# A change to a kernel

A Trainium2 kernel in raw Bass. Each change is traced through the code before it is run; then its result is given, and at the end why.

## The kernel

This version passes the check below. Parts that the changes do not touch are left out, as marked.

~~~python
from contextlib import ExitStack
import concourse.bass as bass
from concourse import mybir
FP32 = mybir.dt.float32
BF16 = mybir.dt.bfloat16
I32 = mybir.dt.int32
U32 = mybir.dt.uint32
ALU = mybir.AluOpType
ACT = mybir.ActivationFunctionType
AX = mybir.AxisListType
P = 128
D = 256
H = 16
# ... lines 14 to 16 left out
DC = D // P
# ... lines 18 to 20 left out
RING = 4
UNROLL = 2 * RING
EPS = 1e-5
SCALE = float(DH) ** -0.5
# ... lines 25 to 34 left out
def build(nc, x, ctx, mask, g_xattn, g_ffn, f8_kernel, in_scale, kernel_scale, f8_bias,
          wq, bq, wk, bk, wv, bv, wo, bo, w_tern, gamma, beta, out):
    NB = x.shape[0]
    x_d = x.rearrange("b s d -> s b d")
# ... lines 39 to 44 left out
    with stack:
        def sb(name, shape, dt):
            return stack.enter_context(nc.sbuf_tensor(name, shape, dt))
        def ps(name, shape, dt):
            return stack.enter_context(nc.psum_tensor(name, shape, dt))
        def sem(name):
            return stack.enter_context(nc.semaphore(name))
        X = sb("X", [P, NB * D], FP32)
        identf = sb("identf", [P, P], FP32)
        ident = sb("ident", [P, P], BF16)
        gate = sb("gate", [P, 4], FP32)
        scales = sb("scales", [P, 4], FP32)
        inv_sk = sb("inv_sk", [P, 1], FP32)
        f8_bias_bc = sb("f8_bias_bc", [P, D], BF16)
        f8_w = sb("f8_w", [P, DC, D], BF16)
# ... lines 60 to 68 left out
        eps_col = sb("eps_col", [P, 2], FP32)
        zeros = sb("zeros", [P, D], BF16)
        stat4 = sb("stat4", [P, NB, 2], FP32)
        rstd4 = sb("rstd4", [P, NB], FP32)
        absmax = sb("absmax", [P, NB], FP32)
        QK = [sb(f"QK{n}", [P, G, 2, HG * DH], FP32) for n in range(RING)]
        parts = [sb(f"parts{n}", [P, G * 2 * HG, BLK, DH], BF16) for n in range(2)]
        stk = [sb(f"stk{n}", [P, 2, H, P], BF16) for n in range(2)]
        rest = sb("rest", [P, 2 * D], FP32)
        V = [sb(f"V{n}", [P, H, VW], FP32) for n in range(RING)]
# ... lines 79 to 82 left out
        a_probs = [stk[0][:, n, :, :].rearrange("p h t -> p (h t)").bitcast(FP32)
                   .rearrange("p (h t) -> p h t", h=H // 2) for n in range(2)]
        spare = stk[1][:, :, :, :].rearrange("p w h t -> p (w h t)").bitcast(FP32)
        a_t, a_e = spare[:, 0:2 * D], spare[:, 2 * D:4 * D]
        a_ctx = [spare[:, (4 + n) * D:(5 + n) * D] for n in range(RING)]
        a_xn = [rest[:, n * D:(n + 1) * D] for n in range(2)]
# ... lines 89 to 95 stand in the diff
        stat = [sb(f"stat{n}", [P, 2], FP32) for n in range(RING)]
        rstd = [sb(f"rstd{n}", [P, 2], FP32) for n in range(RING)]
        stat_f = [sb(f"stat_f{n}", [P, 2], FP32) for n in range(2)]
        rstd_f = [sb(f"rstd_f{n}", [P, 2], FP32) for n in range(2)]
        nmax = sb("nmax", [P, H], FP32)
        shift = sb("shift", [P, 2 * H], BF16)
        shift_T = sb("shift_T", [2 * H, P], BF16)
        rden = sb("rden", [P, H], FP32)
        attn = sb("attn", [P, D], FP32)
# ... lines 105 to 111 stand in the diff
        ff_qT = ff_qT2[:, 0:DC, :]
        heads_eo = sb("heads_eo", [P, 2], FP32)
        a_stat = sb("a_stat", [P, 2, 4, 2], FP32)
        a_rstd = sb("a_rstd", [P, 2, 4], FP32)
# ... lines 116 to 121 stand in the diff
        attn_nT = in_T[:, 0:DC, :]
        c_x = [stk[0][:, :, :, :].rearrange("p w h t -> p (w h t)").bitcast(FP32)[:, n * 2 * D:(n + 1) * 2 * D]
               for n in range(RING)]
        c_f = [stk[1][:, 0, n * 8:(n + 1) * 8, :].rearrange("p h t -> p (h t)").bitcast(FP32)
# ... lines 126 to 131 left out
        mask_b = [f8_w[:, n // 2, n % 2 * P:(n % 2 + 1) * P] for n in range(RING)]
        mask_T = [f8_bias_bc[:, n * P:(n + 1) * P] for n in range(2)]
# ... lines 134 to 140 left out
        bank_m = ps("bank_m", [P, 512], FP32)
        bank_tb = [b[:, :].bitcast(BF16) for b in bank_t]
# ... lines 143 to 159 left out
        pool_own = sem("pool_own")
        vec_own = sem("vec_own")
        x_in = [sem(f"x_in{n}") for n in range(UNROLL)]
        ctx_in = [sem(f"ctx_in{n}") for n in range(RING)]
        mask_in = [sem(f"mask_in{n}") for n in range(2)]
        stats_made = sem("stats_made")
        rstd_made = sem("rstd_made")
        xn_made = sem("xn_made")
# ... lines 168 to 171 left out
        v_made = sem("v_made")
# ... lines 173 to 176 left out
        max_read = sem("max_read")
        shift_made = sem("shift_made")
        shift_Td = sem("shift_Td")
        shift_out = sem("shift_out")
        shift_in = sem("shift_in")
        scores = sem("scores")
        probs_made = sem("probs_made")
        attn_made = sem("attn_made")
        attn_out = sem("attn_out")
        attn_back = sem("attn_back")
        attn_read = sem("attn_read")
        fstats_made = sem("fstats_made")
# ... lines 189 to 194 stand in the diff
        attn_x = sem("attn_x")
        x_added = sem("x_added")
        fq_made = sem("fq_made")
        fq_T = sem("fq_T")
        fq_out = sem("fq_out")
        fy_made = sem("fy_made")
# ... lines 201 to 230 left out
        def part(n, b, which=None):
# ... lines 232 to 238 left out
        def steps(run, lo, hi, first, last, engine, close=lambda: None):
# ... lines 240 to 244 left out
            with engine.Fori(first, last - UNROLL + 1, UNROLL) as i:
                for k in range(UNROLL):
# ... lines 247 to 250 left out
        def steps_a(run, engine, close=lambda: None):
            def outside(i):
                run(i, i % UNROLL, lambda off: 0 <= i + off < NB)
                close()
            for i in range(A_LO, A_FIRST):
                outside(i)
            with engine.Fori(A_FIRST, A_LAST - UNROLL + 1, UNROLL) as i:
                for k in range(UNROLL):
                    run(i + k, (A_FIRST + k) % UNROLL, lambda off: True)
# ... lines 260 to 266 stand in the diff
                return X[:, b * D:(b + 1) * D]
            return X[:, bass.ds(b * D, D)]
        def xs2(b):
            if isinstance(b, int):
                return X[:, b * D:(b + 2) * D]
            return X[:, bass.ds(b * D, 2 * D)]
        def at(t, b):
            return t[:, b, :] if isinstance(b, int) else t[:, bass.ds(b, 1), :].rearrange("p o n -> p (o n)")
# ... lines 275 to 281 left out
        def steps_c(run, lo, hi, first, last, engine, close=lambda: None):
            def outside(i):
                run(i, i % RING, lambda off: 0 <= i + off < NB // 2)
# ... lines 285 to 297 left out
        def _(sp):
            for tile, src in ((gate[:, 0:2], rows(g_xattn)), (gate[:, 2:4], rows(g_ffn)),
                              (scales[:, 0:1], rows(in_scale)), (scales[:, 1:2], rows(kernel_scale)),
                              (f8_bias_bc[:, :], rows(f8_bias)),
                              (f8_w[:, :, :], f8_kernel.rearrange("(c p) n -> p c n", p=P)),
# ... lines 303 to 307 left out
                sp.dma_start(tile, src).then_inc(consts_in, 16)
            for n, w in enumerate((wq, wk, wv, wo, w_tern)):
                sp.dma_start(X[:, (NB - 10 + 2 * n) * D:(NB - 8 + 2 * n) * D].rearrange("p (c n) -> p c n", c=DC),
                             w.rearrange("(c p) n -> p c n", p=P)).then_inc(weights_in, 16)
            def step_a(i, k, live):
                if live(3):
                    if live(-1):
                        sp.wait_ge(slot_used, 1)
# ... lines 316 to 323 stand in the diff
            with sp.Fori(A_FIRST, A_LAST - UNROLL + 1, UNROLL) as i:
                for k in range(UNROLL):
                    step_a(i + k, (A_FIRST + k) % UNROLL, lambda off: True)
            for i in range(A_LAST, A_HI):
                step_a(i, i % UNROLL, lambda off, i=i: 0 <= i + off < NB)
            sp.drain().then_inc(pass_ends[0], 1)
            sp.wait_ge(pass_ends[0], 5)
            def step_b(i, k, live):
                if live(4):
                    if live(2):
                        sp.wait_ge(ctx_used, 1)
                        sp.sem_inc(ctx_used, -1)
                    s = k % 2
                    sp.dma_start(ctx_t[s], at(ctx_d, i + 4)).then_inc(ctx_in[s], 16)
                    if live(2):
                        sp.wait_ge(mask_used, 1)
                        sp.sem_inc(mask_used, -1)
                    sp.dma_start(mask_t[k % 2], at(mask_d, i + 4)).then_inc(mask_in[k % 2], 16)
                if live(0):
                    sp.wait_ge(shift_out, 1)
                    sp.sem_inc(shift_out, -1)
                    sp.dma_start(stk[k % 2][SHIFT_ROW:SHIFT_ROW + 2, 0, :, :], shift_T[:, :]).then_inc(shift_in, 16)
            steps(step_b, B_LO, B_HI, B_FIRST, B_LAST, sp)
            sp.drain().then_inc(pass_ends[1], 1)
            sp.wait_ge(pass_ends[1], 5)
            def step_c(i, k):
                sp.wait_ge(x_done, 1)
                sp.sem_inc(x_done, -1)
                sp.dma_start(at2(out_d, 2 * i), at2(x_view, 2 * i)).then_inc(stored[k], 16)
            with sp.Fori(0, NB // 2 - RING + 1, RING) as i:
                for k in range(RING):
                    step_c(i + k, k)
            for k in range(RING):
                sp.wait_ge(stored[k], 16 * (NB // 2 // RING))
        @block.gpsimd
        def _(pool):
            own = [0]
            def mine(ins):
                own[0] += 1
                ins.then_inc(pool_own, 1)
# ... lines 364 to 370 stand in the diff
            mine(nc.gpsimd.memset(ident[:, :], 0.0))
            mine(nc.gpsimd.memset(identf[:, :], 0.0))
            settle()
            for m in (ident, identf):
                nc.gpsimd.affine_select(out=m[:, :], in_=m[:, :], compare_op=ALU.not_equal, fill=1.0, base=0,
                                        pattern=[[-1, P]], channel_multiplier=1).then_inc(ident_made, 1)
            mine(nc.gpsimd.memset(eps_col[:, 0:1], EPS))
            mine(nc.gpsimd.memset(eps_col[:, 1:2], -0.5))
            mine(nc.gpsimd.memset(zeros[:, :], 0.0))
            mine(nc.gpsimd.memset(zero_col[:, :], 0.0))
            mine(nc.gpsimd.memset(sh, 0.0))
# ... lines 382 to 385 left out
            def inverse_root(dst, tmp, var):
                mine(nc.gpsimd.tensor_tensor(tmp, var, eps_col[:, 0:1], ALU.add))
                settle()
                return nc.gpsimd.tensor_tensor(dst, tmp, eps_col[:, 1:2], ALU.pow)
            def split_parts(k2, k4):
                pool.wait_ge(high_made, 1)
                pool.sem_inc(high_made, -1)
                nc.gpsimd.tensor_tensor(rest[:, :].rearrange("p (h d) -> p h d", d=DH),
                                        QK[k4][:, :, :, :].rearrange("p g w (h d) -> p (g w h) d", d=DH),
                                        part(k2, 0), ALU.subtract).then_inc(rest_made, 1)
            def split_low(k2):
                pool.wait_ge(mid_made, 1)
                pool.sem_inc(mid_made, -1)
                nc.gpsimd.tensor_tensor(part(k2, 2), rest[:, :].rearrange("p (h d) -> p h d", d=DH),
# ... lines 400 to 412 stand in the diff
                    pool.sem_inc(in_out, -1)
# ... lines 414 to 419 stand in the diff
                        mine(v_ins)
                        settle()
                        pool.sem_inc(v_made, 1)
# ... lines 423 to 447 stand in the diff
            pool.wait_ge(pass_ends[0], 5)
            def step_b(i, k, live):
                if live(-3):
                    pool.wait_ge(fstats_made, 1)
# ... lines 452 to 454 left out
                if live(3):
                    pool.wait_ge(stats_made, 1)
                    pool.sem_inc(stats_made, -1)
                    s = (k + 3) % RING
                    inverse_root(rstd[s][:, 0:1], rstd[s][:, 1:2], stat[s][:, 1:2]).then_inc(rstd_made, 1)
                if live(-4):
                    pool.wait_ge(last_normed, 1)
                    pool.sem_inc(last_normed, -1)
                    mine(nc.gpsimd.tensor_tensor(ff_t[:, :], ff_t[:, :], gamma_bc[:, :], ALU.mult))
                    settle()
                    nc.gpsimd.tensor_tensor(ff_t[:, :], ff_t[:, :], beta_bc[:, :], ALU.add).then_inc(last_scaled, 1)
# ... lines 466 to 473 left out
            pool.drain().then_inc(pass_ends[1], 1)
            pool.wait_ge(pass_ends[1], 5)
            def step_c(k):
                pool.wait_ge(fq_out, 1)
                pool.sem_inc(fq_out, -1)
                nc.gpsimd.tensor_scalar(c_qT[k % 2].rearrange("p c b t -> p (c b t)"),
                                        c_f[k % 2].rearrange("p c b t -> p (c b t)"), ROUND, ROUND,
                                        ALU.add, ALU.subtract).then_inc(fq_made, 1)
# ... lines 482 to 485 left out
        def _(act):
            act.wait_ge(consts_in, 16 * 16)
            nc.scalar.activation(gate[:, :], gate[:, :], ACT.Tanh).then_inc(gates_made, 1)
# ... lines 489 to 495 left out
            def copy_stack(k2, g, bank=None):
                act.wait_ge(stack_T, g + 1)
                bank = g % 2 if bank is None else bank
                nc.scalar.activation(stk[k2][:, :, g * HG:(g + 1) * HG, :].rearrange("p w h t -> p w (h t)"),
                                     bank_tb[bank].rearrange("p (w n) -> p w n", w=2), ACT.Copy).then_inc(stack_out, 1)
            def exp_group(g):
                act.wait_ge(scores, g + 1)
                nc.scalar.activation(probs[g % 2][:, :, :], bank_exp[g % 2][:, :, :], ACT.Exp,
                                     scale=SCALE).then_inc(probs_made, 1)
            def copy_shift():
                act.wait_ge(shift_Td, 1)
                act.sem_inc(shift_Td, -1)
                nc.scalar.activation(shift_T[:, :], bank_xb[0][0:2 * H, 0:P], ACT.Copy).then_inc(shift_out, 1)
            def copy_attn():
                act.wait_ge(attn_made, 1)
                act.sem_inc(attn_made, -1)
                nc.scalar.activation(attn_T[:, :, :].rearrange("p g t -> p (g t)"), bank_o[:, :], ACT.Copy)\
                  .then_inc(attn_out, 1)
            def high(k2, k4):
                nc.scalar.activation(part(k2, 0), QK[k4][:, :, :, :].rearrange("p g w (h d) -> p (g w h) d", d=DH),
                                     ACT.Copy).then_inc(high_made, 1)
            def mid(k2):
                act.wait_ge(rest_made, 1)
                act.sem_inc(rest_made, -1)
                nc.scalar.activation(part(k2, 1), rest[:, :].rearrange("p (h d) -> p h d", d=DH), ACT.Copy)\
                  .then_inc(mid_made, 1)
            def exp_pair_of(n):
                act.wait_ge(scores, 1)
                act.sem_inc(scores, -1)
                nc.scalar.activation(a_probs[n], exp_pair[:, :, :, :].rearrange("p i h t -> p (i h) t"), ACT.Exp,
                                     scale=SCALE).then_inc(probs_made, 1)
            def normed(dst, b, s, n):
                return nc.scalar.activation(dst, xs(b), ACT.Identity, bias=a_shift[:, s, n:n + 1],
# ... lines 529 to 567 stand in the diff
            act.wait_ge(pass_ends[0], 5)
            def step_b(i, k, live):
                if live(2):
                    act.wait_ge(in_Td, 1)
                    act.sem_inc(in_Td, -1)
                    nc.scalar.activation(in_T[:, :, :].rearrange("p c t -> p (c t)"), bank_t[1][:, :], ACT.Copy)\
# ... lines 574 to 588 left out
                if live(-2):
                    act.wait_ge(cn_T, 1)
                    act.sem_inc(cn_T, -1)
                    nc.scalar.activation(attn_nT.rearrange("p c t -> p (c t)"), bank_m[:, 0:D],
                                         ACT.Copy).then_inc(cn_out, 1)
# ... lines 594 to 597 left out
                if live(0):
# ... lines 599 to 601 left out
                    nc.scalar.activation(mask_T[k % 2], bank_xb[1][:, 0:P], ACT.Copy).then_inc(mask_out, 1)
# ... lines 603 to 610 left out
            act.drain().then_inc(pass_ends[1], 1)
            act.wait_ge(pass_ends[1], 5)
            def step_c(i, k, live):
                if live(2):
                    nc.scalar.activation(c_x[(k + 2) % RING][:, 0:D], xs(2 * i + 4), ACT.Identity,
                                         bias=col(c_shift, 2 * i + 4), scale=col(rstd4, 2 * i + 4))                      .then_inc(c_centred, 1)
                if live(0):
                    act.wait_ge(fq_T, 1)
                    act.sem_inc(fq_T, -1)
                    for c in range(DC):
                        last = nc.scalar.activation(c_f[k % 2][:, c, :, :],
                                                    bank_t[k % 2][:, :].rearrange("p (b c t) -> p c b t", b=2, c=DC)[:, c],
                                                    ACT.Identity, bias=gb_T[:, 1, c:c + 1], scale=gb_T[:, 0, c:c + 1])
                    last.then_inc(fq_out, 1)
            steps_c(step_c, -2, NB // 2, C_FIRST, C_LAST, act)
        @block.vector
        def _(vec):
            own = [0]
            def mine(ins):
                own[0] += 1
                ins.then_inc(vec_own, 1)
                return own[0]
# ... lines 633 to 639 stand in the diff
            v = nc.vector
            mine(v.memset(ones, 1.0))
            mine(v.memset(a_stat[:, :, :, :], 1.0))
            mine(v.memset(bank_o[:, :], 0.0))
            vec.wait_ge(consts_in, 16 * 16)
            mine(v.reciprocal(scales[:, 2:3], scales[:, 0:1]))
            mine(v.reciprocal(inv_sk[:, :], scales[:, 1:2]))
            mine(v.tensor_tensor(scales[:, 3:4], scales[:, 0:1], scales[:, 1:2], ALU.mult))
            settle()
            mine(v.tensor_scalar(scales[:, 3:4], scales[:, 3:4], 1.0 / (F8_UP * F8_DOWN), None, ALU.mult))
# ... lines 650 to 680 left out
            v.reduce_sum(nmax[:, 0:1], absw, AX.X).then_inc(tern_sum, 1)
# ... lines 682 to 695 left out
            v.tensor_tensor(wt, above, below, ALU.subtract).then_inc(tern_sum, 1)
# ... lines 697 to 705 left out
            v.tensor_tensor(alpha[:, :], alpha[:, :], gate[:, 3:4], ALU.mult).then_inc(setup_done, 1)
            hand_back()
            def normed(dst, b, mean, rs):
                return v.tensor_scalar(dst, xs(b), mean, rs, ALU.subtract, ALU.mult)
# ... lines 710 to 721 left out
            def max_group(g):
                vec.wait_ge(max_scores, g + 1)
                last = v.tensor_reduce(nmax[:, g * HG:(g + 1) * HG], bank_max[g % 2][:, :, :], axis=AX.X,
                                       op=ALU.max, negate=True)
                if g < G - 2:
                    last.then_inc(max_read, 1)
                else:
                    mine(last)
            def shift_high():
                vec.sem_inc(max_scores, -G)
                settle()
                return mine(v.tensor_copy(shift[:, 0:H], nmax[:, :]))
            def shift_low(n_hi):
                settle(n_hi)
                v.tensor_tensor(shift[:, H:2 * H], nmax[:, :], shift[:, 0:H], ALU.subtract).then_inc(shift_made, 1)
            bank_oh = bank_o[:, :].rearrange("p (h c) -> p h c", h=H)
            def attn_normed():
                return v.tensor_tensor(attn[:, :].rearrange("p (h d) -> p h d", d=DH), bank_oh[:, :, 0:DH],
# ... lines 740 to 801 stand in the diff
                                         ALU.mult))
                    settle()
                    mine(v.tensor_scalar(a_e.bitcast(U32), a_t.bitcast(U32), EXPONENT, None, ALU.bitwise_and))
                    settle()
                    v.tensor_scalar(a_e, a_e, F8_LEAST, F8_ROUND, ALU.max, ALU.mult).then_inc(grid_made, 1)
            steps_a(step_a, vec, hand_back)
            vec.drain().then_inc(pass_ends[0], 1)
# ... lines 809 to 816 left out
            def step_b(i, k, live):
# ... lines 818 to 835 left out
                if live(-3):
                    settle(n_bnf)
                    v.bn_aggr(stat_f[nxt][:, :], st6f[:, :]).then_inc(fstats_made, 1)
# ... lines 839 to 842 left out
                if live(3):
                    n_bn = mine(v.bn_stats(st6[:, :], xs(i + 3)))
                if live(-2):
                    settle(n_rden)
                    attn_normed().then_inc(cn_made, 1)
                if live(3):
                    settle(n_bn)
                    v.bn_aggr(stat[s3][:, :], st6[:, :]).then_inc(stats_made, 1)
                if live(-4):
# ... lines 852 to 857 left out
                    normed(ff_t[:, :], i - 4, stat_f[here][:, 0:1], rstd_f[here][:, 0:1]).then_inc(last_normed, 1)
# ... lines 859 to 881 left out
                if live(0):
                    max_group(3)
                    n_hi = shift_high()
                if live(2):
                    vec.wait_ge(v_proj, 1)
                    vec.sem_inc(v_proj, -1)
                    v.tensor_tensor(V[s2][:, :, 0:DH], bank_t[1][:, 0:D].rearrange("p (h d) -> p h d", d=DH),
                                    bv_bc[:, :].rearrange("p (h d) -> p h d", d=DH), ALU.add).then_inc(qkv_read, 1)
# ... lines 890 to 894 left out
                if live(3):
                    vec.wait_ge(rstd_made, 1)
                    vec.sem_inc(rstd_made, -1)
                    normed(xn, i + 3, stat[s3][:, 0:1], rstd[s3][:, 0:1]).then_inc(xn_made, 1)
# ... lines 899 to 903 left out
                if live(1):
                    vec.wait_ge(last_T, 1)
                    vec.sem_inc(last_T, -1)
                    v.tensor_copy(stk[nxt][:, :, (G - 1) * HG:, :].rearrange("p w h t -> p w (h t)"),
                                  bank_tb[1].rearrange("p (w n) -> p w n", w=2)).then_inc(last_out, 1)
# ... lines 909 to 916 left out
            v.tensor_reduce(nmax[:, 0:1], absmax[:, :], axis=AX.X, op=ALU.max).then_inc(scale_in, 1)
# ... lines 918 to 928 left out
            vec.drain().then_inc(pass_ends[1], 1)
            vec.wait_ge(pass_ends[1], 5)
            def c_step(i, k, live):
                if live(-1):
                    vec.wait_ge(fy_made, 1)
                    vec.sem_inc(fy_made, -1)
                    v.scalar_tensor_tensor(xs_pair(2 * i - 2), bank_y[(k + 3) % RING],
                                           nmax[:, 4:5], xs_pair(2 * i - 2), ALU.mult, ALU.add).then_inc(x_done, 1)
                if live(2):
                    v.tensor_scalar(c_x[(k + 2) % RING][:, D:2 * D], xs(2 * i + 5), col(rstd4, 2 * i + 5),
                                    col(c_shift, 2 * i + 5), ALU.mult, ALU.add).then_inc(c_centred_v, 1)
            steps_c(c_step, -2, NB // 2 + 1, C_FIRST, C_LAST, vec)
        @block.tensor
        def _(pe):
            pe.wait_ge(ident_made, 2)
            pe.wait_ge(weights_in, 16 * 5)
            mm = nc.tensor.matmul
# ... lines 946 to 958 left out
            mm(bank_m[:, 0:1], ones, nmax[:, 0:1], start=True, stop=True).then_inc(tern_tot, 1)
            pe.wait_ge(tern_sum, 2)
            mm(bank_m[:, 1:3], ones, nmax[:, 3:5], start=True, stop=True).then_inc(tern_tot, 1)
# ... lines 962 to 964 left out
            def max_group(k2, g, masked=None):
                if g >= 2:
                    pe.wait_ge(max_read, g - 1)
# ... lines 968 to 976 left out
            def exp_group(k2, g, masked=None):
                if g >= 2:
                    pe.wait_ge(probs_made, g - 1)
# ... lines 980 to 988 left out
            def weigh_group(k4, g):
                pe.wait_ge(probs_made, g + 1)
# ... lines 991 to 994 left out
                if g == G - 1:
                    last.then_inc(attn_made, 1)
            def stack_group(k2, g, bank, copied, signal=stack_T):
                if copied:
                    pe.wait_ge(stack_out, copied)
                for w in range(2):
                    for j in range(HG):
                        n = w * HG + j
                        last = nc.tensor.transpose(
                            bank_tb[bank][:, n * P:(n + 1) * P],
                            parts[k2][:, (g * 2 + w) * HG + j, :, :].rearrange("p b d -> p (b d)"), ident[:, :])
                last.then_inc(signal, 1)
            def shift_transpose():
                pe.wait_ge(shift_made, 1)
                pe.sem_inc(shift_made, -1)
                pe.wait_ge(max_read, G - 2)
                pe.sem_inc(max_read, -(G - 2))
                nc.tensor.transpose(bank_xb[0][0:2 * H, 0:P], shift[:, :], ident[:, :]).then_inc(shift_Td, 1)
            def attn_transpose():
                pe.wait_ge(attn_out, 1)
                pe.sem_inc(attn_out, -1)
# ... lines 1016 to 1027 stand in the diff
                            last = mm(max_pair[:, r % 2, 2 * c:2 * c + 2, :], U[now][32 * r:32 * r + 32, c, :],
                                      UM[now][32 * r:32 * r + 32, DC + c, :, :],
                                      start=True, stop=True, skip_group_check=True)
                        if c == DC - 1:
                            last.then_inc(max_scores, 1)
                    if before is not None:
                        for r in (hi, hi + 1):
                            last = mm(exp_pair[:, r % 2, 2 * c:2 * c + 2, :], U[before][32 * r:32 * r + 32, DC + c, :],
                                      UM[before][32 * r:32 * r + 32, c, :, :],
                                      start=False, stop=True, skip_group_check=True)
                        if c == DC - 1:
                            last.then_inc(scores, 1)
            def weigh_pair(k4, n):
                pe.wait_ge(probs_made, 1)
                pe.sem_inc(probs_made, -1)
                for c in range(DC):
                    for j in range(HG):
                        r, e = 2 * n + j // 2, j % 2
                        last = mm(bank_o[32 * j:32 * j + VW, (2 * c + n) * P:(2 * c + n + 1) * P],
                                  V[k4][:, 8 * c + 2 * r + e, :], a_probs[n][:, r % 2 * HG + 2 * c + e, :],
                                  start=True, stop=True)
# ... lines 1049 to 1065 stand in the diff
                    pe.sem_inc(xn_made, -1)
                    pe.wait_ge(ctx_in[s], 16)
                    pe.sem_inc(ctx_in[s], -16)
                    for n in range(2 * DC):
                        src = (a_xn[(k + 1) % 2], a_ctx[s])[n // DC]
# ... lines 1071 to 1112 stand in the diff
            def step_b(i, k, live):
                here, nxt, last4 = k % 2, (k + 1) % 2, (k + 3) % RING
                if live(0):
                    pe.wait_ge(last_out, 1)
                    pe.sem_inc(last_out, -1)
                if live(2):
                    s = k % 2
                    pe.wait_ge(xn_made, 1)
                    pe.sem_inc(xn_made, -1)
# ... lines 1122 to 1203 left out
                if live(-1):
                    weigh_group(last4, 3)
                    pe.sem_inc(probs_made, -G)
            steps(step_b, B_LO, B_HI, B_FIRST, B_LAST, pe)
            pe.drain().then_inc(pass_ends[1], 1)
            pe.wait_ge(pass_ends[1], 5)
            def step_c(i, k, live):
# ... lines 1211 to 1219 left out
                if live(0):
                    pe.wait_ge(fq_made, 1)
                    pe.sem_inc(fq_made, -1)
# ... lines 1223 to 1226 left out
                    last.then_inc(fy_made, 1)
# ... lines 1228 to 1247 left out
~~~

## The check

Each version is built for the chip and then run in the instruction-level simulator with its race detector on. The run must end, and the outputs must be finite and agree with the reference within bounds. A version can fail by a data race, a semaphore race, a deadlock, NaN or inf, wrong values, a read of memory that it has not written, or a refusal by the build. The simulator fills memory that was never written with NaN and refuses most reads of bytes that still belong to an earlier tile.

## Change 1, to the kernel above

~~~diff
--- before.py
+++ after.py
@@ -89,7 +89,7 @@
         probs_b = [t[:, :, :].rearrange("p h t -> p (h t)").bitcast(BF16) for t in probs]
         sh = probs_b[0][:, 0:4 * P]
         ones_b = probs_b[0][:, 4 * P:5 * P]
-        sh_T = probs_b[1][:, 0:4 * P]
+        sh_T = [probs_b[1][:, n * 4 * P:(n + 1) * 4 * P] for n in range(2)]
         attn_T = sb("attn_T", [P, G, P], FP32)
         st6 = sb("st6", [P, 6], FP32)
         st6f = sb("st6f", [P, 6], FP32)
@@ -105,7 +105,7 @@
         ff_xy = sb("ff_xy", [P, 2, D], BF16)
         ff_t = sb("ff_t", [P, D], FP32)
         ff_e = sb("ff_e", [P, D], FP32)
-        a_y = ff_t[:, :].bitcast(BF16).rearrange("p (b n) -> p b n", b=2)
+        a_y = [t[:, :].bitcast(BF16).rearrange("p (b n) -> p b n", b=2) for t in (ff_t, ff_e)]
         ff_qq = sb("ff_qq", [P, 2, D], BF16)
         ff_q = [ff_qq[:, n, :] for n in range(2)]
         ff_qT2 = sb("ff_qT2", [P, 2 * DC, P], BF16)
@@ -116,6 +116,7 @@
         a_shift = sb("a_shift", [P, 2, 4], FP32)
         a_var = sb("a_var", [P, 4], FP32)
         zero_col = sb("zero_col", [P, 1], FP32)
+        a_nmax = sb("a_nmax", [P, 2, H], FP32)
         xn = ff_xy[:, :, :].rearrange("p c n -> p (c n)").bitcast(FP32)
         ctx_t = [QK[2][:, :, :, :].rearrange("p g w n -> p (g w n)")[:, n * D:(n + 1) * D] for n in range(2)]
         in_T = QK[3][:, :, :, :].rearrange("p g w n -> p g (w n)")
@@ -189,6 +190,9 @@
         frstd_made = sem("frstd_made")
         grid_made = sem("grid_made")
         norm_made = sem("norm_made")
+        stats_read = sem("stats_read")
+        y_used = sem("y_used")
+        fq_used = sem("fq_used")
         fx_made = sem("fx_made")
         m_made = sem("m_made")
         y_out = sem("y_out")
@@ -260,7 +264,7 @@
                 close()
             for i in range(A_LAST, A_HI):
                 outside(i)
-        A_LO, A_HI, A_FIRST, A_LAST = -6, NB + 5, 6, 6 + (NB - 12) // UNROLL * UNROLL
+        A_LO, A_HI, A_FIRST, A_LAST = -7, NB + 9, 12, 12 + (NB - 20) // UNROLL * UNROLL
         B_LO, B_HI, B_FIRST, B_LAST = -4, NB + 4, 4, 4 + (NB - 8) // UNROLL * UNROLL
         def xs(b):
             if isinstance(b, int):
@@ -316,8 +320,8 @@
                         sp.sem_inc(slot_used, -1)
                     s = (k + 3) % RING
                     sp.dma_start(a_ctx[s], at(ctx_d, i + 3)).then_inc(ctx_in[s], 16)
-                if live(6):
-                    sp.dma_start(xs(i + 6), at(x_d, i + 6)).then_inc(x_in[(k + 6) % UNROLL], 16)
+                if live(7):
+                    sp.dma_start(xs(i + 7), at(x_d, i + 7)).then_inc(x_in[(k + 7) % UNROLL], 16)
             for i in range(A_LO, A_FIRST):
                 step_a(i, i % UNROLL, lambda off, i=i: 0 <= i + off < NB)
             sp.wait_ge(tern_made, 1)
@@ -364,7 +368,8 @@
             def settle():
                 pool.wait_ge(pool_own, own[0])
             def hand_back():
-                mine(pool.drain())
+                if not own[0]:
+                    return
                 pool.wait_ge(pool_own, own[0])
                 pool.sem_inc(pool_own, -own[0])
                 own[0] = 0
@@ -400,13 +405,21 @@
                                         part(k2, 1), ALU.subtract).then_inc(low_made, 1)
             def step_a(i, k, live):
                 odd = k % 2 == 1
-                if odd and live(-5):
-                    pool.wait_ge(grid_made, 1)
-                    pool.sem_inc(grid_made, -1)
-                    mine(nc.gpsimd.tensor_tensor(a_t, a_t, a_e, ALU.add))
+                if odd and (live(3) or live(-5)):
+                    s = k // 2 % 2
+                    pool.wait_ge(stats_made, 1)
+                    pool.sem_inc(stats_made, -1)
+                    mine(nc.gpsimd.tensor_tensor(a_var[:, :], a_stat[:, s, :, 1],
+                                                 eps_col[:, 0:1].broadcast_to([P, 4]), ALU.add))
+                    mine(nc.gpsimd.tensor_tensor(a_shift[:, s, :], zero_col[:, 0:1].broadcast_to([P, 4]),
+                                                 a_stat[:, s, :, 0], ALU.subtract))
                     settle()
-                    nc.gpsimd.tensor_tensor(ff_qq[:, :, :].rearrange("p b n -> p (b n)"), a_t, a_e, ALU.subtract)\
-                      .then_inc(fq_made, 1)
+                    pool.sem_inc(stats_read, 1)
+                    mine(nc.gpsimd.tensor_tensor(a_rstd[:, s, :], a_var[:, :],
+                                                 eps_col[:, 1:2].broadcast_to([P, 4]), ALU.pow))
+                    settle()
+                    nc.gpsimd.tensor_tensor(a_shift[:, s, :], a_shift[:, s, :], a_rstd[:, s, :], ALU.mult)\
+                      .then_inc(norm_made, 1)
                 if live(1):
                     s = (k + 1) % RING
                     pool.wait_ge(in_out, 1)
@@ -414,6 +427,11 @@
                     mine(nc.gpsimd.tensor_scalar(UM[s][:, :, 0, :], U[s], heads_eo[:, 0:1], 0.0, ALU.mult, ALU.add))
                     nc.gpsimd.tensor_scalar(UM[s][:, :, 1, :], U[s], heads_eo[:, 1:2], 0.0, ALU.mult, ALU.add)\
                       .then_inc(m_made, 1)
+                if live(-3):
+                    pool.wait_ge(attn_x, 1)
+                    pool.sem_inc(attn_x, -1)
+                    nc.gpsimd.tensor_tensor(xs(i - 3), xs(i - 3), attn[:, :], ALU.add).then_inc(x_added, 1)
+                if live(1):
                     v_ins = nc.gpsimd.tensor_scalar(V[s][:, :, 0:DH], a_ctx[s].rearrange("p (h d) -> p h d", d=DH),
                                                     gate[:, 0:1], 0.0, ALU.mult, ALU.add)
                     if live(5):
@@ -423,25 +441,16 @@
                         pool.sem_inc(slot_used, 1)
                     else:
                         v_ins.then_inc(v_made, 1)
-                if live(-2):
-                    pool.wait_ge(attn_x, 1)
-                    pool.sem_inc(attn_x, -1)
-                    pool.sem_inc(attn_read, 1)
-                    nc.gpsimd.tensor_tensor(xs(i - 2), xs(i - 2), attn[:, :], ALU.add).then_inc(x_added, 1)
-                if odd and (live(3) or live(-3)):
-                    s = k // 2 % 2
-                    pool.wait_ge(stats_made, 1)
-                    pool.sem_inc(stats_made, -1)
-                    mine(nc.gpsimd.tensor_tensor(a_var[:, :], a_stat[:, s, :, 1],
-                                                 eps_col[:, 0:1].broadcast_to([P, 4]), ALU.add))
-                    mine(nc.gpsimd.tensor_tensor(a_shift[:, s, :], zero_col[:, 0:1].broadcast_to([P, 4]),
-                                                 a_stat[:, s, :, 0], ALU.subtract))
+                if not odd and live(-6):
+                    pool.wait_ge(grid_made, 1)
+                    pool.sem_inc(grid_made, -1)
+                    mine(nc.gpsimd.tensor_tensor(a_t, a_t, a_e, ALU.add))
                     settle()
-                    mine(nc.gpsimd.tensor_tensor(a_rstd[:, s, :], a_var[:, :],
-                                                 eps_col[:, 1:2].broadcast_to([P, 4]), ALU.pow))
-                    settle()
-                    nc.gpsimd.tensor_tensor(a_shift[:, s, :], a_shift[:, s, :], a_rstd[:, s, :], ALU.mult)\
-                      .then_inc(norm_made, 1)
+                    if live(-8):
+                        pool.wait_ge(fq_used, 1)
+                        pool.sem_inc(fq_used, -1)
+                    nc.gpsimd.tensor_tensor(ff_qq[:, :, :].rearrange("p b n -> p (b n)"), a_t, a_e, ALU.subtract)\
+                      .then_inc(fq_made, 1)
             hand_back()
             steps_a(step_a, pool, hand_back)
             pool.drain().then_inc(pass_ends[0], 1)
@@ -529,39 +538,43 @@
                                             scale=a_rstd[:, s, n:n + 1])
             def step_a(i, k, live):
                 odd = k % 2 == 1
-                if live(-1):
-                    act.wait_ge(shift_Td, 1)
-                    act.sem_inc(shift_Td, -1)
-                    nc.scalar.activation(sh_T, bank_tb[1][:, 0:4 * P], ACT.Copy).then_inc(shift_out, 1)
+                if live(-2):
+                    exp_pair_of(1)
                 if live(1):
                     act.wait_ge(in_Td, 1)
                     act.sem_inc(in_Td, -1)
                     nc.scalar.activation(U[(k + 1) % RING].rearrange("p c t -> p (c t)"), bank_t[0][:, :], ACT.Copy)\
                       .then_inc(in_out, 1)
                 if live(-1):
-                    exp_pair_of(1)
+                    act.wait_ge(shift_Td, 1)
+                    act.sem_inc(shift_Td, -1)
+                    nc.scalar.activation(sh_T[(k + 1) % 2], bank_tb[1][:, 0:4 * P], ACT.Copy).then_inc(shift_out, 1)
+                if not odd and live(-8):
+                    if live(-12):
+                        act.wait_ge(y_used, 1)
+                        act.sem_inc(y_used, -1)
+                    act.wait_ge(fy_made, 1)
+                    act.sem_inc(fy_made, -1)
+                    nc.scalar.activation(a_y[k // 2 % 2].rearrange("p b n -> p (b n)"), bank_m[:, :], ACT.Copy,
+                                         scale=scales[:, 3:4]).then_inc(y_out, 1)
+                if odd and (live(3) or live(-5)):
+                    act.wait_ge(norm_made, 1)
+                    act.sem_inc(norm_made, -1)
                 if odd and live(-5):
+                    normed(ff_xy[:, 0, :], i - 5, k // 2 % 2, 0)
+                    normed(ff_xy[:, 1, :], i - 4, k // 2 % 2, 1).then_inc(fx_made, 1)
+                if not odd and live(2):
+                    for n in range(2):
+                        normed(a_xn[n], i + 2 + n, (k // 2 + 1) % 2, 2 + n).then_inc(xn_made, 1)
+                if live(-2):
+                    exp_pair_of(0)
+                if odd and live(-7):
                     act.wait_ge(fq_T, 1)
                     act.sem_inc(fq_T, -1)
+                    act.sem_inc(fq_used, 1)
                     nc.scalar.activation(ff_qT2[:, :, :].rearrange("p c t -> p (c t)"), bank_tb[1][:, 4 * P:8 * P],
                                          ACT.Copy, scale=F8_UP).then_inc(fq_out, 1)
-                if not odd and (live(2) or live(-4)):
-                    act.wait_ge(norm_made, 1)
-                    act.sem_inc(norm_made, -1)
-                s = (k // 2 + 1) % 2
-                if live(2):
-                    normed(a_xn[k % 2], i + 2, s, 2 + k % 2).then_inc(xn_made, 1)
-                if not odd and live(-4):
-                    normed(ff_xy[:, 0, :], i - 4, s, 0)
-                    normed(ff_xy[:, 1, :], i - 3, s, 1).then_inc(fx_made, 1)
-                if live(-1):
-                    exp_pair_of(0)
-                if odd and live(-5):
-                    act.wait_ge(fy_made, 1)
-                    act.sem_inc(fy_made, -1)
-                    nc.scalar.activation(a_y.rearrange("p b n -> p (b n)"), bank_m[:, :], ACT.Copy,
-                                         scale=scales[:, 3:4]).then_inc(y_out, 1)
-                if live(-1):
+                if live(-2):
                     copy_attn()
             steps_a(step_a, act)
             act.drain().then_inc(pass_ends[0], 1)
@@ -633,7 +646,8 @@
             def settle(n=None):
                 vec.wait_ge(vec_own, own[0] if n is None else n)
             def hand_back():
-                mine(vec.drain())
+                if not own[0]:
+                    return
                 vec.wait_ge(vec_own, own[0])
                 vec.sem_inc(vec_own, -own[0])
                 own[0] = 0
@@ -740,62 +754,76 @@
                                        rden[:, :].rearrange("p (h o) -> p h o", o=1).broadcast_to([P, H, DH]),
                                        ALU.mult)
             sh_v = sh.rearrange("p (b i r) -> p i b r", b=4, i=4)
-            def max_pair_of(n):
+            def max_pair_of(n, k2):
                 vec.wait_ge(max_scores, 1)
                 vec.sem_inc(max_scores, -1)
-                return v.tensor_reduce(nmax[:, n * H // 2:(n + 1) * H // 2],
+                return v.tensor_reduce(a_nmax[:, k2, n * H // 2:(n + 1) * H // 2],
                                        max_pair[:, :, :, :].rearrange("p i h t -> p (i h) t"), axis=AX.X,
                                        op=ALU.max, negate=True)
             def step_a(i, k, live):
                 odd = k % 2 == 1
-                s = k // 2 % 2
-                if live(0):
-                    max_pair_of(0).then_inc(max_read, 1)
-                if live(-2):
+                s, n = (k + 1) // 2 % 2, (k + 1) % 2
+                if live(0):
+                    max_pair_of(0, k % 2).then_inc(max_read, 1)
+                if live(-3):
                     vec.wait_ge(attn_back, 1)
                     vec.sem_inc(attn_back, -1)
                     n_rden = mine(v.reciprocal(rden[:, :], bank_oh[:, :, DH]))
-                if live(4):
-                    vec.wait_ge(x_in[(k + 4) % UNROLL], 16)
-                    vec.sem_inc(x_in[(k + 4) % UNROLL], -16)
-                    n_bn = mine(v.bn_stats(st6[:, :], xs(i + 4)))
-                if live(-2):
+                if live(5):
+                    vec.wait_ge(x_in[(k + 5) % UNROLL], 16)
+                    vec.sem_inc(x_in[(k + 5) % UNROLL], -16)
+                    n_bn = mine(v.bn_stats(st6[:, :], xs(i + 5)))
+                if live(-3):
                     settle(n_rden)
-                    attn_normed().then_inc(attn_x, 1)
-                if live(4):
+                    attn_normed().then_inc(attn_read, 1)
+                if odd and (live(5) or live(-3)) and (live(1) or live(-7)):
+                    vec.wait_ge(stats_read, 1)
+                    vec.sem_inc(stats_read, -1)
+                if live(5):
                     settle(n_bn)
-                    mine(v.bn_aggr(a_stat[:, s, 2 + k % 2, :], st6[:, :]))
-                if not odd and live(-6):
+                    last = v.bn_aggr(a_stat[:, s, 2 + n, :], st6[:, :])
+                    if live(-3):
+                        last.then_inc(attn_x, 1)
+                    else:
+                        mine(last)
+                elif live(-3):
+                    mine(v.drain())
+                    settle()
+                    vec.sem_inc(attn_x, 1)
+                if live(0):
+                    n_max = mine(max_pair_of(1, k % 2))
+                    settle(n_max)
+                    vec.sem_inc(max_read, 1)
+                    n_hi = mine(v.tensor_copy(sh_v[:, :, :, 0], a_nmax[:, k % 2, :].rearrange("p (i b) -> p i b", i=4)))
+                y = a_y[(k // 2 + 1) % 2]
+                if not odd and live(-10):
                     vec.wait_ge(y_out, 1)
                     vec.sem_inc(y_out, -1)
-                    n_y = mine(v.tensor_tensor(a_y, a_y, f8_bias_bc[:, :].rearrange("p (b n) -> p b n", b=1)
+                    n_y = mine(v.tensor_tensor(y, y, f8_bias_bc[:, :].rearrange("p (b n) -> p b n", b=1)
                                                .broadcast_to([P, 2, D]), ALU.add))
-                    settle(n_y)
-                    mine(v.scalar_tensor_tensor(xs2(i - 6), a_y.rearrange("p b n -> p (b n)"), gate[:, 2:3],
-                                                xs2(i - 6), ALU.mult, ALU.add))
-                if live(0):
-                    n_max = mine(max_pair_of(1))
-                    settle(n_max)
-                    n_hi = mine(v.tensor_copy(sh_v[:, :, :, 0], nmax[:, :].rearrange("p (i b) -> p i b", i=4)))
-                if live(-2):
+                if live(-3):
                     vec.wait_ge(x_added, 1)
                     vec.sem_inc(x_added, -1)
-                    n_bn = mine(v.bn_stats(st6f[:, :], xs(i - 2)))
+                    n_bn = mine(v.bn_stats(st6f[:, :], xs(i - 3)))
+                if not odd and live(-10):
+                    settle(n_y)
+                    v.scalar_tensor_tensor(xs2(i - 10), y.rearrange("p b n -> p (b n)"), gate[:, 2:3],
+                                           xs2(i - 10), ALU.mult, ALU.add).then_inc(y_used, 1)
                 if live(0):
                     settle(n_hi)
-                    v.tensor_tensor(sh_v[:, :, :, 1], nmax[:, :].rearrange("p (i b) -> p i b", i=4),
+                    v.tensor_tensor(sh_v[:, :, :, 1], a_nmax[:, k % 2, :].rearrange("p (i b) -> p i b", i=4),
                                     sh_v[:, :, :, 0], ALU.subtract).then_inc(shift_made, 1)
-                if live(-2):
+                if live(-3):
                     settle(n_bn)
-                    last = v.bn_aggr(a_stat[:, s, k % 2, :], st6f[:, :])
+                    last = v.bn_aggr(a_stat[:, s, n, :], st6f[:, :])
                     if odd:
+                        mine(last)
+                    else:
                         last.then_inc(stats_made, 1)
-                    else:
-                        mine(last)
-                elif odd and live(4):
+                elif not odd and live(5):
                     settle()
                     vec.sem_inc(stats_made, 1)
-                if not odd and live(-4):
+                if odd and live(-5):
                     vec.wait_ge(fx_made, 1)
                     vec.sem_inc(fx_made, -1)
                     mine(v.tensor_scalar(a_t, ff_xy[:, :, :].rearrange("p b n -> p (b n)"), scales[:, 2:3], None,
@@ -1016,12 +1044,12 @@
                 for g in range(G):
                     last = nc.tensor.transpose(bank_o[:, g * P:(g + 1) * P], attn_T[:, g, :], identf[:, :])
                 last.then_inc(attn_back, 1)
-            def fill(n, now, before):
+            def fill(n, now, before, ring):
                 lo, hi = 2 * n, 2 * (1 - n)
                 if before is not None:
                     for r in (hi, hi + 1):
                         mm(exp_pair[:, r % 2, :, :], ones_b[32 * r:32 * r + 32, :],
-                           sh_T[32 * r:32 * r + 32, :], start=True, stop=False, skip_group_check=True)
+                           sh_T[ring][32 * r:32 * r + 32, :], start=True, stop=False, skip_group_check=True)
                 for c in range(DC):
                     if now is not None:
                         for r in (lo, lo + 1):
@@ -1049,17 +1077,17 @@
                 return last
             def step_a(i, k, live):
                 odd = k % 2 == 1
-                now, last4 = k % RING, (k + 3) % RING
+                now = k % RING if live(0) else None
+                before = (k + 2) % RING if live(-2) else None
                 if live(0):
                     pe.wait_ge(m_made, 1)
                     pe.sem_inc(m_made, -1)
                 if live(-1):
-                    pe.wait_ge(shift_made, 1)
-                    pe.sem_inc(shift_made, -1)
-                    for b in range(4):
-                        last = nc.tensor.transpose(bank_tb[1][:, b * P:(b + 1) * P], sh[:, b * P:(b + 1) * P],
-                                                   ident[:, :])
-                    last.then_inc(shift_Td, 1)
+                    pe.wait_ge(max_read, 1)
+                    pe.sem_inc(max_read, -1)
+                fill(0, now, before, k % 2)
+                if live(-3):
+                    attn_transpose()
                 if live(1):
                     s = (k + 1) % RING
                     pe.wait_ge(xn_made, 1)
@@ -1071,42 +1099,47 @@
                         last = nc.tensor.transpose(bank_t[0][:, n * P:(n + 1) * P],
                                                    src[:, (n % DC) * P:(n % DC + 1) * P], identf[:, :])
                     last.then_inc(in_Td, 1)
+                if not odd and live(-8):
+                    pe.wait_ge(fq_out, 1)
+                    pe.sem_inc(fq_out, -1)
+                if live(-1):
+                    pe.wait_ge(shift_made, 1)
+                    pe.sem_inc(shift_made, -1)
+                    for b in range(4):
+                        last = nc.tensor.transpose(bank_tb[1][:, b * P:(b + 1) * P], sh[:, b * P:(b + 1) * P],
+                                                   ident[:, :])
+                    last.then_inc(shift_Td, 1)
+                if not odd and live(-8):
+                    for b in range(2):
+                        for c in range(DC):
+                            last = mm(bank_m[:, b * D:(b + 1) * D], ff_qT2[:, DC * b + c, :], f8_w[:, c, :],
+                                      start=c == 0, stop=c == DC - 1)
+                    last.then_inc(fy_made, 1)
+                if live(0):
+                    pe.wait_ge(max_read, 1)
+                    pe.sem_inc(max_read, -1)
+                if live(-2):
+                    pe.wait_ge(probs_made, 1)
+                fill(1, now, before, k % 2)
                 if live(-1):
                     pe.wait_ge(shift_out, 1)
                     pe.sem_inc(shift_out, -1)
-                fill(0, now if live(0) else None, last4 if live(-1) else None)
+                if live(-3):
+                    pe.wait_ge(attn_read, 1)
+                    pe.sem_inc(attn_read, -1)
                 if live(-2):
-                    attn_transpose()
-                if odd and live(-5):
+                    pe.wait_ge(v_made, 1)
+                    pe.sem_inc(v_made, -1)
+                    weigh_pair((k + 2) % RING, 1)
+                if odd and live(-7):
                     pe.wait_ge(fq_made, 1)
                     pe.sem_inc(fq_made, -1)
                     for n in range(2 * DC):
                         last = nc.tensor.transpose(bank_tb[1][:, (4 + n) * P:(5 + n) * P],
                                                    ff_qq[:, n // DC, n % DC * P:(n % DC + 1) * P], ident[:, :])
                     last.then_inc(fq_T, 1)
-                if live(0):
-                    pe.wait_ge(max_read, 1)
-                    pe.sem_inc(max_read, -1)
-                if live(-1):
-                    pe.wait_ge(probs_made, 1)
-                fill(1, now if live(0) else None, last4 if live(-1) else None)
                 if live(-2):
-                    pe.wait_ge(attn_read, 1)
-                    pe.sem_inc(attn_read, -1)
-                if live(-1):
-                    pe.wait_ge(v_made, 1)
-                    pe.sem_inc(v_made, -1)
-                    weigh_pair(last4, 1)
-                if odd and live(-5):
-                    pe.wait_ge(fq_out, 1)
-                    pe.sem_inc(fq_out, -1)
-                    for b in range(2):
-                        for c in range(DC):
-                            last = mm(bank_m[:, b * D:(b + 1) * D], ff_qT2[:, DC * b + c, :], f8_w[:, c, :],
-                                      start=c == 0, stop=c == DC - 1)
-                    last.then_inc(fy_made, 1)
-                if live(-1):
-                    weigh_pair(last4, 0).then_inc(attn_made, 1)
+                    weigh_pair((k + 2) % RING, 0).then_inc(attn_made, 1)
             steps_a(step_a, pe)
             pe.drain().then_inc(pass_ends[0], 1)
             pe.wait_ge(pass_ends[0], 5)
~~~

### Trace

1. Hunks in order.
- `sh_T` becomes two halves of `probs_b[1]`; `a_y` becomes `ff_t` and `ff_e`; `a_nmax` [P,2,H] FP32 is new; semaphores `stats_read`, `y_used`, `fq_used` are new.
- Bounds: `A_LO, A_HI` = -7, NB+9; `A_FIRST` = 12. SP loads x at i+7.
- Both `hand_back` lose their drain.
- Pool: stats block first, attention add at i-3, quantiser finish at even i-6.
- ACT: exp for item i-2, `sh_T` ring, FFN stages at -5, -7, -8.
- Vector: statistics at i+5 and i-3, `a_nmax` ring, `stats_read`, residual at i-10.
- PE: `fill` takes `ring`, uses items i and i-2, and FFN stages move.

2. Bounds. The earliest load is item 0 at i=-7. The latest work is `xs2(i - 10)` at even i=NB+8, item NB-2, inside `A_HI`. In the Fori, i starts at 12, so `live(-12)` holds. `A_LAST` <= NB-8, so i+7 <= NB-2. The slot index uses `(A_FIRST + k) % UNROLL`, starting at 4. SP reaches item 18 before `sp.wait_ge(tern_made, 1)`; weights sit in items NB-10 and up. That is clean for NB >= 29. NB is not printed, so this stays a small risk.

3. `x_in` ring of 8. SP step 1 loads item 8 on `x_in[0]`. Is item 0's count consumed? SP step 1 first waits `slot_used` from pool step -1, which needed item 0's norm, hence vector step -5's wait. It closes.

4. Statistics slots. Vector i=-5 (k=3): s=0, n=0; i=-4 (k=4): s=0, n=1, `stats_made`. Pool i=-3 (k=5): s=0. Vector i=-3 and -2 use s=1; pool -1 uses s=1. Vector i=-1 returns to s=0 and waits `stats_read` from pool -3, which followed `settle()` over both readers. Waits run over odd -1 to NB+1, increments over odd -3 to NB+3: two remain, harmless to a semaphore private to this pass. `stats_made` comes at even -4 to NB+2, its waits at odd -3 to NB+3, equal in number. FFN statistics: vector 3 gives a_stat[0,0], vector 4 a_stat[0,1], pool 5 s=0, ACT 5 slot 0, items 0 and 1.

5. ACT `a_xn`. At i=-2 (k=6) slot (3+1)%2=0, items 0 and 1, two increments. PE -1 reads `a_xn[0]`, PE 0 reads `a_xn[1]`. ACT 0 overwrites both: it waited `in_Td` of PE 0 earlier in the step. No overlap. `a_rstd[0]` is rewritten by pool 9 after ACT 6 read it; pool 7 waited `in_out` from ACT 7, behind ACT 6.

6. Scores. Vector i makes the two max halves in `a_nmax[k%2]`. PE before `fill(1)` waits the first `max_read`; PE i+1 waits the second. Could one increment meet the other wait? The second needs `fill(1)`'s `max_scores`, after the first was taken. Closed. `sh` is rewritten only after max pair 1 of step i, and PE's transposes of item i-1 precede `fill(1)` in the queue. The Trainium skill (TensorE page) states that matmuls complete in program order.

7. `sh_T`. ACT i+1 writes `sh_T[(k + 1) % 2]`, index i%2; PE i+1 waits `shift_out`; PE i+2 passes k%2 = i%2. ACT i+3 rewrites it after `shift_Td` of i+3, behind PE's fills of i+2. Bytes: `probs[1]` viewed as BF16 holds 8P columns, filled exactly by two halves, if HG is 4; `4 * P` per half already matched 16 heads. Other pass-A aliases of that half are not in the printed lines.

8. Bank `bank_t[1]`. Columns 0:4P hold shift transposes, 4P:8P the quantised ones; ACT reads each. PE writes the quantised ones after waiting `shift_out` in that step. PE's next shift transposes at an even step follow the moved `pe.wait_ge(fq_out, 1)`. The tail with `live(-1)` false has no shift. The Trainium skill (PSUM page) makes a same-bank read beside a write a collision; both pairs are separated.

9. Exp and weigh. `fill(0)` makes rows 2, 3 for `exp_pair_of(1)`; PE waits `probs_made` before `fill(1)` overwrites; `weigh_pair` consumes both before the next step. U slot i+1 is slot i-3, last read by PE i-1; ACT i waits `in_Td` of PE i. V has the same distance. `v_made` queues up to a few, all from Pool in item order, so a count of one always covers the next item.

10. `bank_o`. PE transposes item i-3 after `attn_out`; vector's last read carries `attn_read`, and PE waits it before `weigh_pair`. Pool waits `attn_x`, raised by the later `bn_aggr`, or after a drain and settle when `live(5)` is false. Vector is FIFO, so `attn` is complete. Vector waits `x_added` before the next `attn` write.

11. FFN chain, items 0 and 1: ACT 5, vector 5, pool 6, PE 7, ACT 7, PE 8, ACT 8, vector 10. Pool 8 rewrites `ff_qq` after `fq_used` from ACT 7, raised after `fq_T`. `a_t` rewrite at vector 7 waits `fx_made`, from ACT after pool 7's `norm_made`, behind pool 6's last read. `ff_qT2` rewrite at ACT 9 follows `fy_made` at ACT 8. `bank_m` rewrite at PE 10 follows `fq_out` of ACT 9, behind ACT 8's read. `a_y`: ACT 8 (k=0) index 0, vector 10 (k=2) index 0; ACT 12 waits vector 10's `y_used`. Leftovers are one `fq_used` and two `y_used`, unused afterwards.

12. Cycle hunt, odd step. PE: `m_made`, `max_read`, fill 0, transposes, shift, fill 1, weigh 1, quantised transposes, weigh 0. ACT: exp 1, `in_Td`, `shift_Td`, `norm_made`, exp 0, `fq_T`, attention copy. Pool's `norm_made` depends only on vector's previous even step. Vector's `x_added` needs pool, which needs `attn_x` issued earlier. Even step: `fy_made` comes before PE's `max_read`, so ACT reaches it. No cycle appears.

13. Removed drains. `wait_ge(own[0])` still covers every counted instruction before subtracting. Uncounted ones carry other signals; in pass A their results are read by vector or pool only after another wait. Half of pass B's body is left out and cannot be checked for a result that leaned on the drain.

14. Forecast. No race, miscount or cycle follows from the printed lines. The riskiest access is the shared `bank_t[1]`, closed by `shift_out` and the moved `fq_out` wait. Remaining doubt lies in the drains and unseen aliases. It should pass.

Verdict before the run: it passes the check (chance of passing: 77 in 100).

### Result

The version passed the check. It also gave the right result on a Trainium2 chip.

## Why change 1 passed

A near version failed with a data race:

~~~text
RaceCondition: Single-core race (core 0)
WRITE(ff_qq) without proper synchronization with prior op READ(ff_qq) which is PE instruction #6663, but this WRITE is only synchronized with PE instructions through #6662.
Prior Instruction I-8976 :  PE Matmult out=[dt.bfloat16@bank_t1_set+512:[[1024, 128], [1, 128]]] in=[dt.bfloat16@ident_set:[[128, 128], [1, 128]], dt.bfloat16@ff_qq_set:[[512, 128], [1, 128]]] start_tensor_calc=True stop_tensor_calc=True is_transpose=True tile_size=(128, 128) tile_position=(0, 0) 
[cut]
~~~

From that version to this one:

~~~diff
--- before.py
+++ after.py
@@ -193,4 +193,5 @@
         stats_read = sem("stats_read")
         y_used = sem("y_used")
+        fq_used = sem("fq_used")
         fx_made = sem("fx_made")
         m_made = sem("m_made")
@@ -446,4 +447,7 @@
                     mine(nc.gpsimd.tensor_tensor(a_t, a_t, a_e, ALU.add))
                     settle()
+                    if live(-8):
+                        pool.wait_ge(fq_used, 1)
+                        pool.sem_inc(fq_used, -1)
                     nc.gpsimd.tensor_tensor(ff_qq[:, :, :].rearrange("p b n -> p (b n)"), a_t, a_e, ALU.subtract)\
                       .then_inc(fq_made, 1)
@@ -568,4 +572,5 @@
                     act.wait_ge(fq_T, 1)
                     act.sem_inc(fq_T, -1)
+                    act.sem_inc(fq_used, 1)
                     nc.scalar.activation(ff_qT2[:, :, :].rearrange("p c t -> p (c t)"), bank_tb[1][:, 4 * P:8 * P],
                                          ACT.Copy, scale=F8_UP).then_inc(fq_out, 1)
~~~

The rule, from the code and the race message: Pool may rewrite `ff_qq` only after PE's transposes have finished reading it. PE's last transpose carries `fq_T`. ACT waits for that and then runs `act.sem_inc(fq_used, 1)`. Pool waits `pool.wait_ge(fq_used, 1)` before its subtract.

In most steps other waits already give this order. Pool step 8 has waited `in_out` from ACT step 8, and ACT step 7 took `fq_T` before that. When `live(1)` ends, `attn_x` still leads back through `attn_back` to PE's current step. The last even step in which Pool writes `ff_qq`, NB+4, has neither. There only `grid_made` precedes the write. It leads through `fx_made` of ACT step NB+3, which ACT issues before `act.wait_ge(fq_T, 1)`.

The near version lacked the semaphore. Its message names a PE transpose reading `ff_qq` into `bank_t1_set+512`, which is column 4P, the first of the four. Synchronisation reached only the PE instruction before it, #6662, likely the last FFN matmul of step NB+2, whose `fy_made` ACT had taken. This fits Pool step NB+4 against PE step NB+3; the message prints no step, so that pair is likely.

Other hazards are closed too: `sh_T` by its ring, `a_y` by `y_used`, `a_stat` by `stats_read`, and `bank_t[1]` by `shift_out` and `fq_out`.

The trace in hindsight. The forecast was right. Step 11 decided it: it names `fq_used`, "raised after `fq_T`", as the guard of `ff_qq`. It tests only step 8, where `in_out` would also order the write, and misses that the tail step NB+4 alone depends on the new wait.

Step 12 is false in two places. "depends only on vector's previous even step": Pool's queue also puts that `norm_made` behind the previous step's `in_out`, `attn_x`, `grid_made` and `fq_used` waits, where live. "`fy_made` comes before PE's `max_read`": an even step has two such waits, and `fy_made` lies between them.

The counts in steps 2, 4 and 11 recompute. Steps 2, 7 and 13 left doubts over NB, unseen aliases and the removed drains; the simulator pass and the right chip result show no fault from them at this size.

To carry over. When a software pipeline is re-staged and a buffer's writer moves to another step, check the writer's order against the last reader in the tail steps too, where `live` conditions drop the waits that ordered it in the steady state.
